# A change to a kernel

A Trainium2 kernel in Tile for eight cores. Each change is traced through the code before it is run; then its result is given, and at the end why.

## The inputs

From the reference program:

~~~python
kernel_name = 'mk_sandwich_d1_jaxref_r8_2fe901'
~~~

The reference program's inputs, by name, type and shape, before any split over the cores:

~~~text
L0_attn_x: bfloat16 [1, 2048, 128]
L0_attn_Wq: bfloat16 [128, 128]
L0_attn_Wk: bfloat16 [128, 128]
L0_attn_Wv: bfloat16 [128, 128]
L0_attn_gq: bfloat16 [8]
L0_attn_gk: bfloat16 [8]
L0_attn_Wo: bfloat16 [128, 128]
L0_attn_bo: bfloat16 [128]
L0_attn_ln_w: bfloat16 [128]
L0_attn_ln_b: bfloat16 [128]
L0_ffn_ln_gamma: bfloat16 [128]
L0_ffn_ln_beta: bfloat16 [128]
L0_ffn_router_w: bfloat16 [128, 8]
L0_ffn_gate_up_w: bfloat16 [8, 128, 1024]
L0_ffn_down_w: bfloat16 [8, 512, 128]
L0_ffn_shared_gate_up_w: bfloat16 [128, 256]
L0_ffn_shared_down_w: bfloat16 [128, 128]
~~~

## The kernel

This version passes the check below. Lines that stand in the diff are not repeated here, as marked.

~~~python
import math
import numpy as np
import concourse.bass as bass
import concourse.tile as tile
from concourse import mybir
F32 = mybir.dt.float32
BF16 = mybir.dt.bfloat16
F16 = mybir.dt.float16
ACT = mybir.ActivationFunctionType
ALU = mybir.AluOpType
AX = mybir.AxisListType
NCORES = 8
D = 128
H = 16
HD = 8
TOK = 256
NT = TOK // 128
THRESH = 0.29514
SHARP = 15.0
EPS = 1e-5
E = 8
F = 512
FC = F // 128
# ... lines 24 to 31 stand in the diff
    nc = tc.nc
    out = outs[0]
    pid = nc.vector.partition_id()
    NG = len(GROUPS)
    eye = np.eye(128, dtype=np.float16)
    hm = np.zeros((128, H, 32), np.float16)
    for p in range(128):
        hm[p, p // HD, :] = 1.0
    rep = np.zeros((128, 128), np.float16)
    for p in range(128):
        rep[p % HD, p] = 1.0
    iot = np.tile(np.arange(E, dtype=np.float16), (128, 1))
# ... lines 44 to 49 stand in the diff
        tc.sbuf_pool(name="sig", bufs=7) as sgp,
        tc.psum_pool(name="ps_s", bufs=3) as ps_s,
        tc.psum_pool(name="ps_m", bufs=1) as ps_m,
        tc.sbuf_pool(name="gath", bufs=1) as gp,
        tc.manual_schedule(engines={mybir.EngineType.PE, mybir.EngineType.Activation, mybir.EngineType.DVE, mybir.EngineType.Pool}),
    ):
        x_sb = cst.tile([128, NT, D], BF16, name="x_sb")
        nc.sync.dma_start(out=x_sb[:], in_=ins["L0_attn_x"][0].rearrange("(n p) d -> p n d", p=128))
        ident = cst.tile([128, 128], F16, name="ident")
        nc.scalar.dma_start(out=ident[:], in_=eye_d[:])
        wall = cst.tile([128, 3, D], BF16, name="wall")
        nc.sync.dma_start(out=wall[:, 1, :], in_=ins["L0_attn_Wk"][:, :])
        nc.scalar.dma_start(out=wall[:, 0, :], in_=ins["L0_attn_Wq"][:, :])
        lnwb = cst.tile([128, 2], BF16, name="lnwb")
        nc.sync.dma_start(out=lnwb[:, 0:1], in_=ins["L0_attn_ln_w"][:].rearrange("(p o) -> p o", o=1))
        nc.sync.dma_start(out=lnwb[:, 1:2], in_=ins["L0_attn_ln_b"][:].rearrange("(p o) -> p o", o=1))
        consts = cst.tile([128, 256 + H * 32 + E], F16, name="consts")
        nc.sync.dma_start(out=consts[:], in_=c16_d[:])
        nc.sync.dma_start(out=wall[:, 2, :], in_=ins["L0_attn_Wv"][:, :])
        rep_t = consts[0:HD, 0:128]
        hmask = consts[:, 128 : 128 + H * 32].rearrange("p (h q) -> p h q", h=H)
        iota = consts[:, 128 + H * 32 : 128 + H * 32 + E]
        cen_t = consts[:, 128 + H * 32 + E :]
        g8 = cst.tile([HD, 2], BF16, name="g8")
        nc.gpsimd.dma_start(out=g8[:, 0:1], in_=ins["L0_attn_gq"][:].rearrange("(p o) -> p o", o=1))
        nc.gpsimd.dma_start(out=g8[:, 1:2], in_=ins["L0_attn_gk"][:].rearrange("(p o) -> p o", o=1))
        mhalf = cst.tile([128, 1], F32, name="mhalf")
        nc.gpsimd.memset(mhalf[:], -0.5)
        ones = cst.tile([128, 512], F16, name="ones")
        nc.vector.memset(ones[:], 1.0)
# ... lines 80 to 86 stand in the diff
        nc.scalar.activation(out=warm[:], in_=ones[:, 0:1], func=ACT.Sqrt)
        idle_ps = ps_m.tile([128, 512], F32, name="idle_ps", tag="acc")
        def keep_warm(k, ps=None):
            for _ in range(k):
                nc.tensor.matmul(idle_ps[:] if ps is None else ps, lhsT=ones[:, 0:128], rhs=ones[:], start=True, stop=True, skip_group_check=True)
        keep_warm(7)
        st = wk.tile([128, NT, 6], F32, name="st")
        mv = cst.tile([128, NT, 2], F32, name="mv")
        xch = wk.tile([128, NT, D], F16, name="xch")
        for n in range(NT):
            nc.vector.bn_stats(out=st[:, n, :], in_=x_sb[:, n, :])
        for n in range(NT):
            nc.vector.bn_aggr(out=mv[:, n, :], in_=st[:, n, :])
        va = wk.tile([128, 2, NT], F32, name="va")
        nc.vector.tensor_scalar(out=va[:, 1, :], in0=mv[:, :, 1], scalar1=1.0 + EPS, scalar2=EPS * EPS, op0=ALU.mult, op1=ALU.add)
        nc.vector.tensor_scalar(out=va[:, 0, :], in0=mv[:, :, 1], scalar1=EPS, scalar2=None, op0=ALU.add)
        sd = wk.tile([128, 2, NT], F32, name="sd")
        nc.scalar.activation(out=sd[:], in_=va[:], func=ACT.Sqrt)
        rs = cst.tile([128, 2, NT], F32, name="rs")
        nc.vector.reciprocal(out=rs[:], in_=sd[:])
        for n in range(NT):
            nc.vector.tensor_scalar(out=xch[:, n, :], in0=x_sb[:, n, :], scalar1=mv[:, n, 0:1], scalar2=rs[:, 1, n : n + 1], op0=ALU.subtract, op1=ALU.mult)
        rv = wk.tile([128, NT], F32, name="rv")
        nc.vector.tensor_tensor(out=rv[:], in0=rs[:, 0, :], in1=sd[:, 1, :], op=ALU.mult)
        xT_ps = ps_s.tile([128, NT, 128], F16, name="xT_ps", tag="s")
        xT = wk.tile([128, NT, 128], F16, name="xT")
        xTs = wk.tile([128, NT, 128], F16, name="xTs")
        for n in range(NT):
            nc.tensor.transpose(xT_ps[:, n, :], xch[:, n, :], ident[:])
        keep_warm(1)
        for n in range(NT):
            nc.vector.tensor_scalar(out=xTs[:, n, :], in0=xT_ps[:, n, :], scalar1=lnwb[:, 0:1], scalar2=lnwb[:, 1:2], op0=ALU.mult, op1=ALU.add)
        nc.scalar.copy(out=xT[:], in_=xT_ps[:])
        qk_ps = ps_s.tile([128, NT, 512], F32, name="qk_ps", tag="s")
        for n in range(NT):
            nc.tensor.matmul(qk_ps[:, n, 0 : 2 * D], lhsT=xTs[:, n, :], rhs=wall[:, 0:2, :], start=True, stop=True)
        vg_ps = ps_s.tile([128, 2, 512], F32, name="vg_ps", tag="s")
        for n in range(NT):
            nc.tensor.matmul(vg_ps[:, 0, n * D : (n + 1) * D], lhsT=xT[:, n, :], rhs=wall[:, 2, :], start=True, stop=True)
        nc.tensor.matmul(vg_ps[:, 0, NT * D : NT * D + 2], lhsT=rep_t, rhs=g8[:], start=True, stop=True)
        gcol = cst.tile([128, 2], F32, name="gcol")
        keep_warm(4)
        qT = cst.tile([128, TOK], F16, name="qT")
        sq = wk.tile([128, NT, 2 * H, HD], F32, name="sq")
        ss = wk.tile([128, NT, 2 * H], F32, name="ss")
        nrm = wk.tile([128, NT, 2 * H], F32, name="nrm")
# ... lines 133 to 141 stand in the diff
                in0=qT[:, n * 128 + p0 : n * 128 + p0 + m].rearrange("p (o a q) -> p o a q", o=1, q=32).to_broadcast([128, h1 - h0, a, 32]),
                in1=hmask[:, h0:h1, :].unsqueeze(2).to_broadcast([128, h1 - h0, a, 32]),
                op=ALU.mult,
            )
        v_sb = wk.tile([128, NT, D], F32, name="v_sb")
        bd = cst.tile([128, 2, H, HD], F16, name="bd")
        def l2_scale(n):
            nc.vector.scalar_tensor_tensor(
                out=qkh[:, n],
                in0=rn[:, n, :].unsqueeze(2).to_broadcast([128, 2 * H, HD]),
                scalar=1e12,
                in1=qk_ps[:, n, 0 : 2 * D].rearrange("p (h d) -> p h d", d=HD),
                op0=ALU.min,
                op1=ALU.mult,
            )
        def l2_transpose(n):
            qkT_ps = ps_m.tile([128, 2, 128], F16, name="qkT_ps", tag="m")
            for t in (0, 1):
                nc.tensor.transpose(qkT_ps[:, t, :], qkh[:, n, t * H : (t + 1) * H, :].rearrange("p h d -> p (h d)"), ident[:])
            return qkT_ps
        def l2_copy(n, qkT_ps):
            nc.vector.tensor_copy(out=qT[:, n * 128 : (n + 1) * 128], in_=qkT_ps[:, 0, :])
            nc.vector.tensor_copy(out=mine[:, n * 128 : (n + 1) * 128], in_=qkT_ps[:, 1, :])
        for n in range(NT):
            nc.scalar.activation(out=sq[:, n].rearrange("p a b -> p (a b)"), in_=qk_ps[:, n, 0 : 2 * D], func=ACT.Square)
            nc.vector.tensor_reduce(out=ss[:, n, :], in_=sq[:, n], axis=AX.X, op=ALU.add)
        nc.scalar.copy(out=gcol[:], in_=vg_ps[:, 0, NT * D : NT * D + 2])
        for n in range(NT):
            nc.scalar.activation(out=nrm[:, n, :], in_=ss[:, n, :], func=ACT.Sqrt)
        nc.scalar.activation(out=dummy[:], in_=nrm[:, NT - 1, 0:1], func=ACT.Sigmoid)
        nc.vector.reciprocal(out=rn[:, 0, :], in_=nrm[:, 0, :])
        l2_scale(0)
        t0_ps = l2_transpose(0)
        keep_warm(2)
        nc.vector.reciprocal(out=rn[:, 1, :], in_=nrm[:, 1, :])
        l2_copy(0, t0_ps)
# ... lines 178 to 183 stand in the diff
            nc.gpsimd.tensor_scalar(out=bd[:, t], in0=hmask[:, :, 0:HD], scalar1=gcol[:, t : t + 1], scalar2=None, op0=ALU.mult)
        flags = {"started": False}
# ... lines 186 to 192 stand in the diff
        def emit_s(u):
            g, cols = u
            ps = ps_s.tile([128, 2, 512], F32, name="s_ps", tag="s")
            q = qmg[g][:].rearrange("p h q -> p (h q)")
            for k, (j, n, c) in enumerate(cols):
                nc.tensor.matmul(ps[:, k, :], lhsT=kv[j][:, n * 128 : (n + 1) * 128], rhs=q[:, c : c + 512], start=True, stop=True)
            sg = sgp.tile([128, 2, 512], F16, name="sg")
            nc.scalar.activation(out=sg[:], in_=ps[:], func=ACT.Sigmoid, bias=-SHARP * THRESH, scale=SHARP)
# ... lines 201 to 214 stand in the diff
                        stop=True,
                        skip_group_check=True,
                    )
                    flags["started"] = True
        EARLY = 3
        sched = []
        for g in range(EARLY):
            sched += [(u, False) for u in unit_list(g, [0])]
        NEARLY = len(sched)
        for g in range(NG):
            us = unit_list(g, range(0 if g >= EARLY else 1, NCORES))
            sched += [(u, i == len(us) - 1) for i, u in enumerate(us)]
        pend = []
        def push_s(i):
            u, last = sched[i]
            pend.append((u, emit_s(u), last))
# ... lines 231 to 245 stand in the diff
                emit_av(pu, psg)
        last_copy = None
        for j in range(1, NCORES):
            t = cst.tile([128, 2 * TOK], F16, name=f"kv{j}")
            last_copy = nc.vector.tensor_copy(out=t[:], in_=every[:, bass.ds((pid + j) % NCORES, 1), :].rearrange("p o f -> p (o f)"))
            kv[j] = t
        def later(d):
            tc.add_manual_dep(d.ins, last_copy.ins.name, mybir.DependencyInfo(mybir.DependencyClass.Sync, mybir.DependencyReason.DATA), reason="after the gather")
        def load(shape, src, name, dt=BF16):
# ... lines 255 to 272 stand in the diff
        later(nc.sync.dma_start(out=gbb[:, 1:2], in_=ins["L0_ffn_ln_beta"][:].rearrange("(p o) -> p o", o=1)))
        rw = load([128, E], ins["L0_ffn_router_w"][:, :], "rw")
        sgu = load([128, 256], ins["L0_ffn_shared_gate_up_w"][:, :], "sgu")
        sdn = load([128, D], ins["L0_ffn_shared_down_w"][:, :], "sdn")
        guw = cst.tile([128, E, 2 * F], BF16, name="guw")
        dnw = cst.tile([128, E, FC, D], BF16, name="dnw")
# ... lines 279 to 366 stand in the diff
            r1 = wk.tile([128, 1], F32, name="r1", tag="r1")
            nc.gpsimd.tensor_tensor(out=r1[P], in0=s[P, 0:1], in1=mhalf[P], op=ALU.pow)
            yield
            yield
            yield
            v2 = wk.tile([128, 2], F32, name="v2", tag="v2")
            nc.vector.scalar_tensor_tensor(out=v2[P, 0:1], in0=r1[P], scalar=-EPS * (1.0 + EPS), in1=s[P, 1:2], op0=ALU.mult, op1=ALU.add)
            nc.vector.scalar_tensor_tensor(out=v2[P, 1:2], in0=v2[P, 0:1], scalar=r1[P], in1=var1[P, n : n + 1], op0=ALU.mult, op1=ALU.add)
            r2 = wk.tile([128, 1], F32, name="r2", tag="r2")
            nc.gpsimd.tensor_tensor(out=r2[P], in0=v2[P, 1:2], in1=mhalf[P], op=ALU.pow)
            x1c = wk.tile([128, D], F32, name="x1c", tag=f"x1c{g}", bufs=1)
            nc.vector.scalar_tensor_tensor(out=x1c[P], in0=a[P, 0:D], scalar=r1[P], in1=xc[P, n, :], op0=ALU.mult, op1=ALU.add)
            yield
            yield
            yield
            xb = wk.tile([128, D], F16, name="xb", tag="xb")
            nc.vector.tensor_scalar(out=xb[P], in0=x1c[P], scalar1=r2[P], scalar2=None, op0=ALU.mult)
            yield
            bT_ps = ps_m.tile([128, 128], F16, name="bT_ps", tag="m")
            nc.tensor.transpose(bT_ps[:, :m], xb[P], ident[P, p0 : p0 + m])
            warm_up(2)
            bT = wk.tile([128, 128], F16, name="bT", tag=f"bT{g}", bufs=1)
            nc.vector.tensor_scalar(out=bT[:, :m], in0=bT_ps[:, :m], scalar1=gbb[:, 0:1], scalar2=gbb[:, 1:2], op0=ALU.mult, op1=ALU.add)
            yield
            yield
            combT = wk.tile([128, E, 128], F16, name="bTc", tag=f"bTc{g}", bufs=1)
            def gate_mm(gu, es):
                nf = FC if es[0] < E else 1
                for k, e in enumerate(es):
                    for f in range(nf):
                        lw = guw[:, e, f * 128 : (f + 1) * 128] if e < E else sgu[:, 0:128]
                        o = (k * nf + f) * m
                        nc.tensor.matmul(gu[:, 0, o : o + m], lhsT=lw, rhs=bT[:, :m], start=True, stop=True)
            def up_mm(gu, es):
                nf = FC if es[0] < E else 1
                for k, e in enumerate(es):
                    for f in range(nf):
                        lw = guw[:, e, F + f * 128 : F + (f + 1) * 128] if e < E else sgu[:, 128:256]
                        o = (k * nf + f) * m
                        nc.tensor.matmul(gu[:, 1, o : o + m], lhsT=lw, rhs=combT[:, e, :m] if e < E else bT[:, :m], start=True, stop=True)
            def sigma(gu, w):
# ... lines 408 to 415 stand in the diff
            def h_part(gu, b, w):
                h = wk.tile([128, 512], BF16, name="h", tag=f"h{g}", bufs=5)
                nc.vector.scalar_tensor_tensor(out=h[:, :w], in0=b[:, :w], scalar=10.0 * SIG10, in1=gu[:, 1, :w], op0=ALU.min, op1=ALU.mult)
                return h
            def router():
                l_ps = ps_m.tile([128, E], F32, name="l_ps", tag="m")
                nc.tensor.matmul(l_ps[P], lhsT=bT[:, :m], rhs=rw[:], start=True, stop=True)
                mx = wk.tile([128, 8], F32, name="mx", tag="mx")
                nc.vector.max(out=mx[P], in_=l_ps[P])
                ix = wk.tile([128, 8], mybir.dt.uint32, name="ix", tag="ix")
                nc.vector.max_index(out=ix[P], in_max=mx[P], in_values=l_ps[P])
                ixf = wk.tile([128, 2], F32, name="ixf", tag="ixf")
                nc.vector.tensor_copy(out=ixf[P], in_=ix[P, 0:2])
                return mx, ixf
            def router_weights(mx, ixf):
                w2 = wk.tile([128, 2], F32, name="w2", tag="w2")
                nc.scalar.activation(out=w2[P, 0:1], in_=mx[P, 1:2], func=ACT.Sigmoid, bias=mx[P, 0:1], scale=-1.0)
                nc.scalar.activation(out=w2[P, 1:2], in_=mx[P, 0:1], func=ACT.Sigmoid, bias=mx[P, 1:2], scale=-1.0)
                cm = wk.tile([128, 2, E], F32, name="cm", tag="cm")
                for i in range(2):
                    nc.vector.tensor_scalar(out=cm[P, i], in0=iota[P], scalar1=ixf[P, i : i + 1], scalar2=w2[P, i : i + 1], op0=ALU.is_equal, op1=ALU.mult)
                comb = wk.tile([128, E], F16, name="comb", tag="comb")
                nc.vector.tensor_tensor(out=comb[P], in0=cm[P, 0], in1=cm[P, 1], op=ALU.add)
                return comb
            def spread(comb):
                cb = ps_m.tile([128, 512], F32, name="cb", tag="m")
                for e in range(E):
                    nc.tensor.matmul(
                        cb[:, e * m : (e + 1) * m], lhsT=comb[P, e : e + 1].to_broadcast([m, 128]), rhs=ident[P, p0 : p0 + m], start=True, stop=True
                    )
                nc.vector.tensor_tensor(
                    out=combT[:, :, :m],
                    in0=cb[:, : E * m].rearrange("p (e q) -> p e q", e=E),
                    in1=bT[:, :m].rearrange("p (o q) -> p o q", o=1).to_broadcast([128, E, m]),
                    op=ALU.mult,
# ... lines 451 to 470 stand in the diff
                sgm = sigma(gu, width(batches[0]))
# ... lines 472 to 533 stand in the diff
            nc.tensor.matmul(f_ps[P], lhsT=yT[:, :m], rhs=cen_t, start=True, stop=True)
            f = wk.tile([128, D + 1], F32, name="f", tag=f"f{g}", bufs=1)
            nc.gpsimd.memset(f[P, D:], math.sqrt(EPS * D))
            nc.vector.tensor_copy(out=f[P, 0:D], in_=f_ps[P])
            s3 = wk.tile([128, 1], F32, name="s3", tag="s3")
            junk2 = wk.tile([128, D + 1], F32, name="junk2", tag="junk2")
            nc.vector.scalar_tensor_tensor(out=junk2[P], in0=f[P], scalar=1.0 / D, in1=f[P], op0=ALU.mult, op1=ALU.mult, accum_out=s3[P])
            r3 = wk.tile([128, 1], F32, name="r3", tag="r3")
            nc.gpsimd.tensor_tensor(out=r3[P], in0=s3[P], in1=mhalf[P], op=ALU.pow)
            xr = wk.tile([128, D], F32, name="xr", tag=f"xr{g}", bufs=1)
            nc.vector.tensor_scalar(out=xr[P], in0=x1c[P], scalar1=mv[P, n, 0:1], scalar2=None, op0=ALU.add)
            yield
            yield
            yield
            nc.vector.scalar_tensor_tensor(out=fin[P, n, :], in0=f[P, 0:D], scalar=r3[P], in1=xr[P], op0=ALU.mult, op1=ALU.add)
            yield
            ev = evs[g]
            k = cc.remote_dma_broadcast_einops(ev[:], fin[P, n, :], remote_sem=cc.sems[1 + g], repeat="R p f -> S p R f")
            cc.wait_inc(cc.sems[1 + g], k, acquire=[ev[:]])
            nc.sync.dma_start(out=out[0].rearrange("(r t) d -> t r d", r=NCORES)[n * 128 + p0 : n * 128 + p0 + m], in_=ev[:])
        running = [setup()]
        def step():
            for r in list(running):
                if next(r, "end") == "end":
                    running.remove(r)
        def pop_av():
            pu, psg, pl = pend.pop(0)
            emit_av(pu, psg)
            if pl:
                r = rest(pu[0], pu[0] == NG - 1)
                next(r)
                running.append(r)
        hold = 0
        for i in range(NEARLY, len(sched)):
            push_s(i)
            step()
            if hold:
                hold -= 1
            elif len(pend) > 2:
                pop_av()
                if sched[i - len(pend)][1]:
                    hold = 2
                elif len(pend) > 2:
                    pop_av()
            step()
        while pend:
            pop_av()
        while running:
            step()
        ccm.__exit__(None, None, None)
~~~

## The check

Each version is built for the chip and then run in the instruction-level simulator with its race detector on. The run must end, and the outputs must be finite and agree with the reference within bounds. A version can fail by a data race, a semaphore race, a deadlock, NaN or inf, wrong values, a read of memory that it has not written, or a refusal by the build. The simulator fills memory that was never written with NaN and refuses most reads of bytes that still belong to an earlier tile. Tile gives a tile its slot at its first write; tiles of one tag take their slots in the order in which the code first writes them, while other ready work may be reordered; a deadlock over slots is found when the kernel is built. The race detector takes semaphore waits and drains, with what follows from them, as order. Queue order serves between TensorE's matmuls and transposes, except in the row-tile case below; on another engine it does not order a compute instruction's write after an earlier compute instruction's read, whatever the distance. It also counts as data races, when nothing orders them, two engines on one PSUM bank and 32-partition quadrant, reads included; two matmuls from different row tiles of one tiling mode into one bank and quadrant; and two Pool instructions in which different Q7 cores both read or both write the same 16 partitions, the cores being counted from each operand's start partition. A wait on an engine's compute instruction covers its earlier compute instructions. Most reads of SBUF or PSUM bytes last written under another tensor's name are refused, padding included.

## Change 1, to the kernel above

~~~diff
--- before.py
+++ after.py
@@ -24,8 +24,9 @@
 SIG10 = 1.0 / (1.0 + math.exp(-10.0))
 SIGM10 = 1.0 / (1.0 + math.exp(10.0))
 ALL = [list(range(NCORES))]
-GROUPS = [(0, 0, 64), (0, 64, 64), (1, 0, 64), (1, 64, 32), (1, 96, 32)]
-SLOTS = 4
+GROUPS = [(0, 0), (0, 64), (1, 0), (1, 64)]
+M = 64
+HPM = 128 // M
 def input_shard_spec():
     return {"L0_attn_x": (None, ("core_a", "core_b", "hbm"), None)}
 def kernel(tc, ins, outs):
@@ -44,6 +45,11 @@
     cen = (np.eye(128) - 1.0 / 128.0).astype(np.float16)
     eye_d = nc.inline_tensor(eye, name="eye_table")
     c16_d = nc.inline_tensor(np.concatenate([rep, hm.reshape(128, -1), iot, cen], axis=1), name="c16_table")
+    pos = np.zeros((128, HPM), np.float32)
+    for p in range(128):
+        pos[p, (p // HD) % HPM] = 1.0
+    c32 = np.concatenate([pos, np.full((128, 1), math.sqrt(EPS * D)), np.ones((128, 64))], axis=1).astype(np.float32)
+    c32_d = nc.inline_tensor(c32, name="c32_table")
     with (
         tc.sbuf_pool(name="const", bufs=1) as cst,
         tc.sbuf_pool(name="work", bufs=2) as wk,
@@ -80,7 +86,7 @@
         mine = gp.tile([128, 2 * TOK], F16, name="mine")
         every = gp.tile([128, NCORES, 2 * TOK], F16, name="every")
         fin = gp.tile([128, NT, D], BF16, name="fin")
-        evs = [gp.tile([m, NCORES, D], BF16, name=f"ev{g}") for g, (n, p0, m) in enumerate(GROUPS)]
+        evs = [gp.tile([M, NCORES, D], BF16, name=f"ev{g}") for g, (n, p0) in enumerate(GROUPS)]
         ccm = tc.collective(replica_groups=ALL, shared_outs=[every[:]] + [e[:] for e in evs], sems=1 + NG)
         cc = ccm.__enter__()
         warm = wk.tile([128, 1], F32, name="warm")
@@ -133,9 +139,10 @@
         rn = wk.tile([128, NT, 2 * H], F32, name="rn")
         qkh = wk.tile([128, NT, 2 * H, HD], F16, name="qkh")
         dummy = wk.tile([128, 1], F32, name="dummy")
-        qmg = [cst.tile([128, H, m], F16, name=f"qm{g}") for g, (n, p0, m) in enumerate(GROUPS)]
+        qmg = [cst.tile([128, H, M], F16, name=f"qm{g}") for g, (n, p0) in enumerate(GROUPS)]
         def make_qm(g, h0, h1):
-            n, p0, m = GROUPS[g]
+            n, p0 = GROUPS[g]
+            m = M
             a = m // 32
             nc.vector.tensor_tensor(
                 out=qmg[g][:, h0:h1, :].rearrange("p h (a q) -> p h a q", q=32),
@@ -178,6 +185,7 @@
         make_qm(0, 0, 8)
         make_qm(0, 8, 16)
         l2_scale(1)
+        make_qm(1, 0, 8)
         for n in range(NT):
             nc.scalar.activation(out=v_sb[:, n, :], in_=vg_ps[:, 0, n * D : (n + 1) * D], func=ACT.Copy, scale=rv[:, n : n + 1])
         for t in (1, 0):
@@ -186,7 +194,7 @@
         accs = {}
         kv = [mine] + [None] * (NCORES - 1)
         def unit_list(g, js):
-            m = GROUPS[g][2]
+            m = M
             kts = [(j, n) for j in js for n in range(NT)]
             cols = [(j, n, c) for j, n in kts for c in range(0, H * m, 512)]
             return [(g, cols[i : i + 2]) for i in range(0, len(cols), 2)]
@@ -201,14 +209,14 @@
             return sg
         def emit_av(u, sg):
             g, cols = u
-            m = GROUPS[g][2]
+            m = M
             w = HD * (128 // m)
             acc = accs["acc"]
             for k, (j, n, c) in enumerate(cols):
                 for b in range(4):
                     i = c // 128 + b
                     nc.tensor.matmul(
-                        acc[:, g % SLOTS, i * w : (i + 1) * w],
+                        acc[:, g, i * w : (i + 1) * w],
                         lhsT=sg[:, k, b * 128 : (b + 1) * 128],
                         rhs=kv[j][:, TOK + n * 128 + i * w : TOK + n * 128 + (i + 1) * w],
                         start=not flags["started"],
@@ -231,15 +239,16 @@
         push_s(0)
         t1_ps = l2_transpose(1)
         l2_copy(1, t1_ps)
+        push_s(1)
+        make_qm(1, 8, 16)
         for n in range(NT):
             nc.tensor.matmul(vg_ps[:, 1, n * D : (n + 1) * D], lhsT=mine[:, n * 128 : (n + 1) * 128], rhs=bd[:, 1].rearrange("p h d -> p (h d)"), start=True, stop=True)
         nc.vector.tensor_tensor(out=mine[:, TOK:], in0=vg_ps[:, 1, 0 : NT * D], in1=v_sb[:].rearrange("p n d -> p (n d)"), op=ALU.mult)
         inc = cc.remote_dma_broadcast_einops(every[:], mine[:], remote_sem=cc.sems[0], repeat="R p f -> S p R f")
         cc.wait_inc(cc.sems[0], inc, acquire=[every[:]])
-        accs["acc"] = ps_m.tile([128, SLOTS, D], F32, name="acc", tag="acc")
-        make_qm(1, 0, H)
+        accs["acc"] = ps_m.tile([128, NG, D], F32, name="acc", tag="acc")
         make_qm(2, 0, H)
-        for i in range(1, NEARLY):
+        for i in range(2, NEARLY):
             push_s(i)
             if len(pend) > 2:
                 pu, psg, pl = pend.pop(0)
@@ -255,18 +264,8 @@
             t = cst.tile(shape, dt, name=name)
             later(nc.sync.dma_start(out=t[:], in_=src))
             return t
-        hpms = sorted({128 // m for _, _, m in GROUPS})
-        wor = {}
-        for hpm in hpms:
-            wt = cst.tile([128 // hpm, hpm, D], BF16, name=f"wor{hpm}")
-            for i in range(H // hpm):
-                later(
-                    nc.sync.dma_start(
-                        out=wt[i * HD : (i + 1) * HD, :, :],
-                        in_=ins["L0_attn_Wo"][i * hpm * HD : (i + 1) * hpm * HD, :].rearrange("(hh d) o -> d hh o", hh=hpm),
-                    )
-                )
-            wor[hpm] = wt
+        wo = load([128, D], ins["L0_attn_Wo"][:, :], "wo")
+        c32_t = load([128, HPM + 65], c32_d[:], "c32", F32)
         bob = load([128, D], ins["L0_attn_bo"][:].partition_broadcast(128), "bob")
         gbb = cst.tile([128, 2], BF16, name="gbb")
         later(nc.sync.dma_start(out=gbb[:, 0:1], in_=ins["L0_ffn_ln_gamma"][:].rearrange("(p o) -> p o", o=1)))
@@ -279,88 +278,76 @@
         for e in range(E):
             later(nc.sync.dma_start(out=guw[:, e, :], in_=ins["L0_ffn_gate_up_w"][e]))
             later(nc.sync.dma_start(out=dnw[:, e, :, :], in_=ins["L0_ffn_down_w"][e].rearrange("(c p) d -> p c d", p=128)))
-        wog, bdp, gTg = {}, {}, []
+        gMg = []
         xc = cst.tile([128, NT, D], F32, name="xc")
         var1 = cst.tile([128, NT], F32, name="var1")
-        boch = cst.tile([1, D], F16, name="boch")
-        boc = cst.tile([128, D], F32, name="boc")
+        boc = cst.tile([128, D + 1], F32, name="boc")
+        woc = cst.tile([128, D], F16, name="woc")
         def setup():
             yield
             for n in range(NT):
                 nc.vector.tensor_scalar(out=xc[:, n, :], in0=x_sb[:, n, :], scalar1=mv[:, n, 0:1], scalar2=None, op0=ALU.subtract)
-            for hpm in hpms:
-                bdp[hpm] = cst.tile([128, hpm, H // hpm, HD], F16, name=f"bdp{hpm}")
-                nc.vector.tensor_copy(out=bdp[hpm][:], in_=bd[:, 0].rearrange("p (i hh) d -> p hh i d", hh=hpm))
-            yield
             nc.vector.tensor_scalar(out=var1[:], in0=mv[:, :, 1], scalar1=1.0 + EPS, scalar2=1.0 + EPS + EPS * EPS, op0=ALU.mult, op1=ALU.add)
-            for g, (n, p0, m) in enumerate(GROUPS):
-                yield
-                yield
-                hpm = 128 // m
+            for _ in range(6):
+                yield
+            wom = wk.tile([128, 2], F32, name="wom")
+            nc.vector.tensor_reduce(out=wom[:, 0:1], in_=wo[:], axis=AX.X, op=ALU.add)
+            nc.vector.tensor_reduce(out=wom[:, 1:2], in_=bob[:], axis=AX.X, op=ALU.add)
+            nc.vector.tensor_scalar(out=wom[:], in0=wom[:], scalar1=1.0 / D, scalar2=None, op0=ALU.mult)
+            nc.vector.tensor_scalar(out=woc[:], in0=wo[:], scalar1=wom[:, 0:1], scalar2=None, op0=ALU.subtract)
+            nc.vector.tensor_scalar(out=boc[:, 0:D], in0=bob[:], scalar1=wom[:, 1:2], scalar2=None, op0=ALU.subtract)
+            nc.vector.tensor_copy(out=boc[:, D:], in_=c32_t[:, HPM : HPM + 1])
+            for g, (n, p0) in enumerate(GROUPS):
                 if g >= EARLY:
                     make_qm(g, 0, H)
-                gt_ps = ps_m.tile([128, 128], F32, name="gt_ps", tag="m")
-                gT = cst.tile([m, hpm, m], F32, name=f"gT{g}")
-                for hh in range(hpm):
-                    nc.tensor.matmul(
-                        gt_ps[:m, hh * m : (hh + 1) * m],
-                        lhsT=bdp[hpm][:, hh].rearrange("p i d -> p (i d)"),
-                        rhs=qT[:, n * 128 + p0 : n * 128 + p0 + m],
-                        start=True,
-                        stop=True,
-                    )
-                nc.vector.tensor_copy(out=gT[:].rearrange("p a b -> p (a b)"), in_=gt_ps[:m, :])
-                gTg.append(gT)
-            for _ in range(8):
-                yield
-            for hpm in hpms:
-                p = 128 // hpm
-                wom = wk.tile([128, hpm], F32, name="wom", tag=f"wom{hpm}")
-                nc.vector.tensor_reduce(out=wom[:p], in_=wor[hpm][:], axis=AX.X, op=ALU.add)
-                nc.vector.tensor_scalar(out=wom[:p], in0=wom[:p], scalar1=1.0 / D, scalar2=None, op0=ALU.mult)
-                wt = cst.tile([p, hpm, D], F16, name=f"wog{hpm}")
-                nc.vector.tensor_tensor(out=wt[:], in0=wor[hpm][:], in1=wom[:p].unsqueeze(2).to_broadcast([p, hpm, D]), op=ALU.subtract)
-                wog[hpm] = wt
-            bom = wk.tile([128, 1], F32, name="bom")
-            nc.vector.tensor_reduce(out=bom[:], in_=bob[:], axis=AX.X, op=ALU.add)
-            nc.vector.tensor_scalar(out=bom[:], in0=bom[:], scalar1=1.0 / D, scalar2=None, op0=ALU.mult)
-            nc.vector.tensor_scalar(out=boc[:], in0=bob[:], scalar1=bom[:], scalar2=None, op0=ALU.subtract)
-            nc.vector.tensor_copy(out=boch[:], in_=boc[0:1, :])
+                yield
+                yield
+                gt_ps = ps_m.tile([128, M], F32, name="gt_ps", tag="m")
+                nc.tensor.matmul(gt_ps[:], lhsT=bd[:, 0].rearrange("p h d -> p (h d)"), rhs=qT[:, n * 128 + p0 : n * 128 + p0 + M], start=True, stop=True)
+                gM = cst.tile([128, HPM, M], F32, name=f"gM{g}")
+                for hh in range(HPM):
+                    nc.vector.tensor_scalar(out=gM[:, hh, :], in0=gt_ps[:], scalar1=c32_t[:, hh : hh + 1], scalar2=None, op0=ALU.mult)
+                gMg.append(gM)
         def rest(g, tail):
-            n, p0, m = GROUPS[g]
-            hpm = 128 // m
+            n, p0 = GROUPS[g]
+            m = M
             P = slice(p0, p0 + m)
             acc = accs["acc"]
-            cg = wk.tile([128, m], F16, name="cg", tag="cg")
-            for hh in range(hpm):
-                nc.vector.tensor_copy(
-                    out=cg[hh * m : (hh + 1) * m, :].rearrange("p (i d) -> p i d", d=HD),
-                    in_=acc[hh * m : (hh + 1) * m, g % SLOTS, :].rearrange("p (i hh d) -> p hh i d", hh=hpm, d=HD)[:, hh],
-                )
-            if g + SLOTS < NG:
-                nc.vector.memset(acc[:, g % SLOTS, :], 0.0)
+            cg = wk.tile([128, D], F16, name="cg", tag="cg")
+            nc.vector.tensor_copy(out=cg[:], in_=acc[:, g, :])
+            nc.vector.memset(acc[:, g, 0:m], 0.0)
+            yield
             yield
             yield
             def warm_up(k):
                 if tail:
-                    keep_warm(k, acc[:].rearrange("p a b -> p (a b)"))
+                    gw = ps_s.tile([128, 512], F32, name="idle2_ps", tag="s")
+                    keep_warm(k, gw[:])
             cT_ps = ps_m.tile([128, 128], F16, name="cT_ps", tag="m")
-            nc.tensor.transpose(cT_ps[:m, :], cg[:], ident[:])
-            cT = wk.tile([128, hpm, m], F16, name="cT", tag="cT")
-            nc.vector.tensor_tensor(out=cT[:m], in0=cT_ps[:m, :].rearrange("p (a b) -> p a b", a=hpm), in1=gTg[g][:], op=ALU.mult)
+            nc.tensor.transpose(cT_ps[:], cg[:], ident[:])
+            cT = wk.tile([128, HPM, m], F16, name="cT", tag="cT")
+            nc.vector.tensor_tensor(out=cT[:], in0=cT_ps[:].rearrange("p (a b) -> p a b", a=HPM), in1=gMg[g][:], op=ALU.mult)
             warm_up(2)
             yield
             yield
-            a_ps = ps_m.tile([128, D], F32, name="a_ps", tag="m")
-            for hh in range(hpm):
-                nc.tensor.matmul(a_ps[P, :], lhsT=cT[:m, hh, :], rhs=wog[hpm][:, hh, :], start=hh == 0, stop=hh == hpm - 1)
+            a_ps = ps_m.tile([128, D + 1], F32, name="a_ps", tag="m")
+            if tail:
+                nc.tensor.matmul(a_ps[P, :], lhsT=c32_t[0:1, HPM + 1 : HPM + 1 + m], rhs=boc[0:1, :], start=True, stop=False)
+            for hh in range(HPM):
+                nc.tensor.matmul(a_ps[P, 0:D], lhsT=cT[:, hh, :], rhs=woc[:], start=hh == 0 and not tail, stop=hh == HPM - 1)
             warm_up(6)
-            a = wk.tile([128, D + 1], F32, name="a", tag=f"a{g}", bufs=1)
-            nc.gpsimd.memset(a[P, D:], math.sqrt(EPS * D))
-            nc.vector.tensor_tensor(out=a[P, 0:D], in0=a_ps[P, :], in1=boc[P], op=ALU.add)
+            if tail:
+                a = a_ps
+            else:
+                a = wk.tile([128, D + 1], F32, name="a", tag=f"a{g}", bufs=1)
+                nc.gpsimd.memset(a[P, D:], math.sqrt(EPS * D))
+                nc.vector.tensor_tensor(out=a[P, 0:D], in0=a_ps[P, 0:D], in1=boc[P, 0:D], op=ALU.add)
             s = wk.tile([128, 2], F32, name="s12", tag=f"s12{g}", bufs=1)
             junk = wk.tile([128, 2, D + 1], F32, name="junk", tag="junk")
-            nc.vector.scalar_tensor_tensor(out=junk[P, 0], in0=a[P], scalar=1.0 / D, in1=a[P], op0=ALU.mult, op1=ALU.mult, accum_out=s[P, 0:1])
+            if tail:
+                nc.scalar.activation(out=junk[P, 0], in_=a[P], func=ACT.Square, scale=1.0 / math.sqrt(D), accum_out=s[P, 0:1])
+            else:
+                nc.vector.scalar_tensor_tensor(out=junk[P, 0], in0=a[P], scalar=1.0 / D, in1=a[P], op0=ALU.mult, op1=ALU.mult, accum_out=s[P, 0:1])
             nc.vector.scalar_tensor_tensor(
                 out=junk[P, 1, 0:D], in0=a[P, 0:D], scalar=2.0 * (1.0 + EPS) / D, in1=xc[P, n, :], op0=ALU.mult, op1=ALU.mult, accum_out=s[P, 1:2]
             )
@@ -408,8 +395,8 @@
                 sgm = wk.tile([128, 512], F16, name="sgm", tag=f"sgm{g}", bufs=3)
                 nc.scalar.activation(out=sgm[:, :w], in_=gu[:, 0, :w], func=ACT.Sigmoid)
                 return sgm
-            def b_part(gu, sgm, w):
-                nc.vector.tensor_scalar(out=sgm[:, :w], in0=sgm[:, :w], scalar1=SIGM10, scalar2=None, op0=ALU.max)
+            def b_part(gu, sgm, w, eng=None):
+                (eng or nc.vector).tensor_scalar(out=sgm[:, :w], in0=sgm[:, :w], scalar1=SIGM10, scalar2=None, op0=ALU.max)
                 b = wk.tile([128, 512], F16, name="b", tag="b", bufs=4)
                 nc.vector.scalar_tensor_tensor(out=b[:, :w], in0=gu[:, 0, :w], scalar=-10.0, in1=sgm[:, :w], op0=ALU.max, op1=ALU.mult)
                 return b
@@ -451,20 +438,26 @@
                 )
             be = 128 // m
             batches = [[E]] + [list(range(i, i + be)) for i in range(0, E, be)]
-            hs = []
-            def y_mms():
-                for es, h in hs:
-                    nf = FC if es[0] < E else 1
-                    for k, e in enumerate(es):
-                        for f in range(nf):
-                            o = (k * nf + f) * m
-                            yield h[:, o : o + m], dnw[:, e, f, :] if e < E else sdn[:]
+            yT_ps = acc[:, g, 0:m]
+            def y_mm(es, h, last=False):
+                nf = FC if es[0] < E else 1
+                for k, e in enumerate(es):
+                    for f in range(nf):
+                        o = (k * nf + f) * m
+                        nc.tensor.matmul(
+                            yT_ps,
+                            lhsT=dnw[:, e, f, :] if e < E else sdn[:],
+                            rhs=h[:, o : o + m],
+                            start=False,
+                            stop=True,
+                            skip_group_check=True,
+                        )
             def width(es):
                 return len(es) * (FC if es[0] < E else 1) * m
             def new_gu():
                 return ps_s.tile([128, 2, 512], F32, name="gu_ps", tag="s")
-            rt = router()
             if not tail:
+                rt = router()
                 gu = new_gu()
                 gate_mm(gu, batches[0])
                 up_mm(gu, batches[0])
@@ -472,62 +465,66 @@
                 yield
                 yield
                 comb = router_weights(*rt)
-                hs.append((batches[0], h_part(gu, b_part(gu, sgm, width(batches[0])), width(batches[0]))))
+                todo = (batches[0], gu, sgm)
                 yield
                 yield
                 yield
                 spread(comb)
                 yield
                 yield
-                prev = None
+                ready = None
                 for es in batches[1:]:
                     gu = new_gu()
                     gate_mm(gu, es)
+                    sgm = sigma(gu, width(es))
+                    te, tg, ts = todo
+                    done = (te, h_part(tg, b_part(tg, ts, width(te)), width(te)))
+                    todo = (es, gu, sgm)
+                    yield
                     up_mm(gu, es)
-                    sgm = sigma(gu, width(es))
-                    if prev is not None:
-                        pe_, pg, ps_ = prev
-                        hs.append((pe_, h_part(pg, b_part(pg, ps_, width(pe_)), width(pe_))))
-                    prev = (es, gu, sgm)
+                    yield
+                    if ready is not None:
+                        y_mm(*ready)
+                    ready = done
                     yield
                     yield
-                pe_, pg, ps_ = prev
-                hs.append((pe_, h_part(pg, b_part(pg, ps_, width(pe_)), width(pe_))))
-                yield
-                yield
-                yield
-                yT_ps = ps_m.tile([128, 128], F32, name="yT_ps", tag="m")
-                mms = list(y_mms())
-                for i, (h, wd) in enumerate(mms):
-                    nc.tensor.matmul(yT_ps[:, :m], lhsT=wd, rhs=h, start=i == 0, stop=i == len(mms) - 1)
+                te, tg, ts = todo
+                done = (te, h_part(tg, b_part(tg, ts, width(te)), width(te)))
+                yield
+                y_mm(*ready)
+                yield
+                yield
+                yield
+                y_mm(*done)
             else:
-                gus = []
-                for es in batches[:3]:
-                    gu = new_gu()
-                    gate_mm(gu, es)
-                    gus.append(gu)
-                up_mm(gus[0], batches[0])
+                rt = router()
+                gus, sgs = [], []
+                for i in range(3):
+                    gus.append(new_gu())
+                    gate_mm(gus[i], batches[i])
+                    if i == 0:
+                        up_mm(gus[0], batches[0])
+                sgs.append(sigma(gus[0], width(batches[0])))
                 comb = router_weights(*rt)
-                sgs = [sigma(gus[i], width(batches[i])) for i in range(3)]
+                sgs += [sigma(gus[i], width(batches[i])) for i in (1, 2)]
+                bs = [b_part(gus[0], sgs[0], width(batches[0]))]
+                h = h_part(gus[0], bs[0], width(batches[0]))
                 spread(comb)
-                bs = [b_part(gus[i], sgs[i], width(batches[i])) for i in range(2)]
-                for i, es in enumerate(batches):
-                    if 1 <= i < 3:
-                        up_mm(gus[i], es)
-                    elif i >= 3:
+                bs.append(b_part(gus[1], sgs[1], width(batches[1])))
+                y_mm(batches[0], h)
+                for i in range(1, len(batches)):
+                    es = batches[i]
+                    up_mm(gus[i], es)
+                    if i + 2 < len(batches):
                         gus.append(new_gu())
-                        gate_mm(gus[i], es)
-                        up_mm(gus[i], es)
-                        sgs.append(sigma(gus[i], width(es)))
-                    if len(bs) <= i:
-                        bs.append(b_part(gus[i], sgs[i], width(es)))
-                    hs.append((es, h_part(gus[i], bs[i], width(es))))
-                yT_ps = ps_m.tile([128, 128], F32, name="yT_ps", tag="m")
-                mms = list(y_mms())
-                for i, (h, wd) in enumerate(mms):
-                    nc.tensor.matmul(yT_ps[:, :m], lhsT=wd, rhs=h, start=i == 0, stop=i == len(mms) - 1)
+                        gate_mm(gus[i + 2], batches[i + 2])
+                        sgs.append(sigma(gus[i + 2], width(batches[i + 2])))
+                    if i + 1 < len(batches):
+                        bs.append(b_part(gus[i + 1], sgs[i + 1], width(batches[i + 1]), nc.gpsimd))
+                    h = h_part(gus[i], bs[i], width(es))
+                    y_mm(es, h)
             yT = wk.tile([128, 128], F16, name="yT", tag="yT")
-            nc.vector.tensor_copy(out=yT[:, :m], in_=yT_ps[:, :m])
+            nc.vector.tensor_copy(out=yT[:, :m], in_=yT_ps)
             yield
             yield
             f_ps = ps_m.tile([128, D], F32, name="f_ps", tag="m")
~~~

### Trace

**Step 1. Hunks in order.**
- GROUPS becomes four (n, p0) pairs, with M=64 and HPM=2.
- c32_d is new, F32 [128, 67]: 2 mask columns, 1 constant, 64 ones.
- evs and qmg take M rows or columns.
- `make_qm(1, …)` is split and moved up. `push_s(1)` moves ahead of the vg matmuls. acc stays [128, 4, 128].
- wor/bdp/wog/gTg give way to wo, woc, gMg and boc [128, 129].
- rest: cg copies the whole acc slot, then acc[:, g, 0:64] is zeroed. Warm-ups use an "s" tile. The tail adds its bias on the PE and keeps `a` in PSUM.
- b_part gains an engine argument. y_mm accumulates into acc instead of a "m" tile. The tail is reordered and some of its b_parts run on `nc.gpsimd`.

**Step 2. PSUM space.** ps_s holds 3 × 2 banks and ps_m holds "m" and "acc". acc has 4 × 128 × 4 = 2048 bytes, one bank. The total is 8 banks, which fits.

**Step 3. Early units.** Each group has 1024 columns, so `unit_list(g, [0])` gives 2 units and NEARLY = 6. Unit 1 is j=0, n=1 and reads mine[:, 128:256], written by `l2_copy(1, t1_ps)` just before `push_s(1)`. The "s" order is xT, qk, vg, s0, s1, so s1 can take qk's slot; qk's last reader `l2_scale(1)` is already issued. Group 1's units 2 and 3 come after both halves of make_qm(1). Closed.

**Step 4. Attention algebra.** An acc partition is hh·64+q and a column is i·16+hh'·8+d. After the transpose, row hd meets gM, whose mask `(p // HD) % HPM` keeps hh'=hh. Summing two matmuls with woc restores the heads, and Wo keeps its natural row order. The c32 columns are 2+1+64 = 67 = HPM+65. The values agree.

**Step 5. Is accumulation onto the zeroed slot sound?** The first emit_av starts the bank and covers 128 partitions. Columns i·16 for i=0..7 then set the written-bits of all 128 columns of a slot. The Trainium skill's PSUM page says VectorE writes leave those bits alone and a later matmul without the flag adds where a bit is set. After `memset(acc[:, g, 0:m], 0.0)`, y_mm with start=False therefore adds to 0. No later start=True reaches acc, because warm_up now writes gw. Closed.

**Step 6. Schedule.** sched has 6+14·3+16 = 64 units, with last units at 19, 33, 47 and 63. Unit 47 pops at i=49, so rest(2) takes 1+2·14 = 29 steps by i=63 and stands at yield 30. rest(3), the tail, starts at yield 1. Final step k moves rest(2) from yield 29+k to 30+k and rest(3) from k to k+1.

**Step 7. Does the longer life of a_ps close a slot cycle on "m"?** a_ps is written at k=5 and last read by x1c at k=8. rest(2) passes yields 34 to 38 there, its last batch, which takes no "m" tile. Its f_ps comes in the segment from yield 43, at k=14, and is copied in that segment. rest(3)'s bT_ps is at k=12. No cycle.

**Step 8. "s" slots.** At k=3..5 the live tiles are gu of trip 3, gw and gu of trip 4, at most three, and gw needs only the PE to finish. In the tail, gus[3] needs gus[0], whose h_part is already issued; gus[4] needs gus[1], whose h_part closes i=1. sgs[3] and sgs[4] likewise follow the b_parts of 0 and 1. Closed.

**Step 9. The tail's PSUM operands.** scalar_tensor_tensor on `a[P, 0:D]` has one PSUM input and xc from SBUF, which is legal. The ACT Square and the DVE read of a_ps share a bank, and Tile orders two engines' accesses to one bank of one tile. The K=1 fp32 matmul precedes K=128 ones in the bank. rep_t's K=8 matmul beside K=128 ones in vg_ps is the same mix. Column 128 is written with stop=False only; no printed line shows the builder rejecting that, so it stays a small doubt.

**Step 10. Pool work added to the tail.** `bs.append(b_part(gus[i + 1], sgs[i + 1], width(batches[i + 1]), nc.gpsimd))` runs for i=1, 2, 3, in place on sgm[:, :w], partitions 0-127 from start 0. Cores 4-7 therefore read and write partitions 64-127. Operands and immediate are legal: SBUF only, one tensor input.

Its earlier neighbours: r1 and r2 of group 3 use P = 64:128, counted from start 64 as cores 0-3. r2 feeds xb on DVE, then bT, the gate matmuls and the sigma on ACT, on which b_part waits. That chain orders them. rest(2)'s Pool work is on 0:64, where the core numbers agree.

**Step 11. Its later neighbour.** After the last b_part (i=3), the next printed Pool instruction is the tail's `nc.gpsimd.memset(f[P, D:], math.sqrt(EPS * D))` at k=16. rest(2) puts nothing on Pool at k=15 or 16, since its f memset and r3 fell at k=14, ahead of rest(3)'s turn.

The memset writes partitions 64-127 from start 64, so cores 0-3. The last b_part writes the same partitions with cores 4-7. What orders them? f has tag f3 with bufs=1 and is used once, so there is no earlier accessor to wait for. The memset takes no input. The yT copy and f_ps matmul that precede it in the code run on DVE and PE and touch other tiles. In the printed lines nothing makes Pool wait for that b_part's completion.

Queue order does not help: the Trainium skill's GPSIMD page says consecutive Pool instructions are not a barrier between the cores, each core moving on once its share is done. The check counts two different cores writing the same 16 partitions as a data race.

**Step 12. Did the earlier version have this pair?** Its rest() Pool work was all on narrow P slices. The full-width bd scaling lay far back, behind pow results that Pool had since waited on. The full-width Pool write close before a P=64 write is new.

**Step 13. Forecast.** Values, slots and PSUM bits close. The fault is the unordered pair in step 11, met on every schedule because the Pool queue order is fixed and no wait stands between. What could spare it is a guard by the builder for Pool cores, which no printed line shows. A data race is expected.

Verdict before the run: it fails with a data race (chance of passing: 24 in 100).

### Result

The version passed the check.

## Why change 1 passed

A near version read memory that it had not written, or went out of bounds:

~~~text
concourse.bass_interp.WorkerFailure: Worker process crashed during simulation: 1 (exit code 1), 2 (exit code 1), 3 (exit code 1), 4 (exit code 1), 5 (exit code 1), 6 (exit code 1), 7 (exit code 1), 8 (exit code 1)
Worker 1 raised RuntimeError: Attempt to read data for sbuf tensor mine_136 (id: 14) accessed memory that's uninitialized
(The other workers' errors are in this exception's `raised`, and on stderr.)
~~~

From that version to this one:

~~~diff
--- before.py
+++ after.py
@@ -239,6 +239,6 @@
         push_s(0)
         t1_ps = l2_transpose(1)
+        l2_copy(1, t1_ps)
         push_s(1)
-        l2_copy(1, t1_ps)
         make_qm(1, 8, 16)
         for n in range(NT):
~~~

The early place most easily broken is `push_s(1)`. With `M = 64` a group has H·m = 1024 columns, so `range(0, H * m, 512)` gives two per key tile. `unit_list(0, [0])` therefore makes unit 0 from n=0 and unit 1 from n=1. Through `lhsT=kv[j][:, n * 128 : (n + 1) * 128]`, with `kv = [mine] + …`, unit 1 reads `mine[:, 128:256]`.

The only earlier writer of those columns is `l2_copy(1, t1_ps)`, whose second copy fills `mine[:, n * 128 : (n + 1) * 128]`. It stands before `push_s(1)`, so the matmul becomes a read after that write and Tile makes TensorE wait. In the near version the two lines are swapped. The read then has no earlier writer to wait for, and worker 1's message names tensor `mine_136` as uninitialized, which fits this read. All eight workers exited with code 1, but the other seven messages are not printed.

The rule comes from the code's order and the message: dependencies follow the order of accesses, so Tile cannot supply a writer that comes later.

The new Pool `tensor_scalar` calls also drew no report. Why their pair with the memset of `f` is accepted, the printed lines do not show.

On a chip. No chip run of this version is shown, and a pass in the simulator leaves that open.

The trace in hindsight. Step 11 went wrong. It said "In the printed lines nothing makes Pool wait for that b_part's completion" and step 13 turned this into "met on every schedule". The core count is right: `b_part(…, nc.gpsimd)` on start 0 uses cores 4 to 7 for partitions 64 to 127, and the memset of `f[P, D:]` from start 64 uses cores 0 to 3. What was assumed is that Tile adds no order where no bytes overlap. Yet apart from `later(...)` and `cc.wait_inc(...)` no printed line states a wait by hand; Tile makes the other waits, so an unseen wait was a poor base for "met on every schedule". Step 13 did name a builder's guard for Pool cores as what could spare the pair. The pass shows the pair was not reported; likely Tile orders it, but no message confirms that.

Step 3 was right and met the deciding line: unit 1 is n=1, and its writer precedes `push_s(1)`. It closed this in one sentence without marking it as the change's riskiest moved read. Step 9's doubt about column 128 with stop=False is also settled for the build by the pass.

To carry over. When a Tile kernel moves a unit of work earlier, work out which slice that unit reads and find its writer above the moved line. Do not forecast a certain Pool race in Tile code merely because the source prints no wait.
